# A change to a kernel

A Trainium2 kernel in raw Bass. Each change is traced through the code before it is run; then its result is given, and at the end why.

## The inputs

The reference program's inputs, by name, type and shape:

~~~text
L0_attn_x: float32 [8, 512, 128]
L0_attn_ln_g: float32 [128]
L0_attn_ln_b: float32 [128]
L0_attn_w_xproj: float32 [128, 192]
L0_attn_w_dt: float32 [64, 128]
L0_attn_b_dt: float32 [128]
L0_attn_A_log: float32 [128, 64]
L0_attn_D_ssm: float32 [128]
L0_attn_w_ssm_out: float32 [128, 128]
L0_attn_wq: float32 [128, 128]
L0_attn_wk: float32 [128, 32]
L0_attn_wv: float32 [128, 32]
L0_attn_wo: float32 [128, 128]
L0_attn_rel_bias: float32 [65, 16]
L0_attn_w_wm: float32 [128, 128]
L0_attn_b_wm: float32 [128]
L0_attn_episodic: float32 [1, 512, 16]
L0_attn_w_dc1: float32 [16, 64]
L0_attn_b_dc1: float32 [64]
L0_attn_w_dc2: float32 [64, 128]
L0_attn_b_dc2: float32 [128]
L0_attn_w_imp: float32 [128, 1]
L0_attn_b_imp: float32 [1]
L0_attn_w_conv: float32 [128, 4]
L0_attn_b_conv: float32 [128]
L0_ffn_kernel: float32 [128, 128]
L0_ffn_bias: float32 [128]
L0_ffn_a: float32 [128, 16]
L0_ffn_b: float32 [16, 128]
~~~

## The kernel

This version passes the check below. Parts that the changes do not touch are left out, as marked.

~~~python
from contextlib import ExitStack
import concourse.bass as bass
from concourse import mybir
F32 = mybir.dt.float32
BF16 = mybir.dt.bfloat16
ALU = mybir.AluOpType
ACT = mybir.ActivationFunctionType
AX = mybir.AxisListType
NB = 8
L = 512
D = 128
NT = L // 128
H, KVH, HD = 16, 4, 8
REP = H // KVH
W = 32
NBLK = L // W
HALO = W
LP = L + 2 * HALO
# ... lines 19 to 26 left out
UNITS = D // 2
GROUPS = UNITS // 4
RW_ATTN, RW_SSM, RW_CONV, RW_MEM, MEM_MIX = 0.2, 0.45, 0.15, 0.2, 0.3
ROUND = 12582912.0
RELPAD = 160
PRE = {n: i for i, n in enumerate(["xaT", "xnT", "dti", "dtpre", "B", "C", "q", "k", "v"])}
MEM = {n: i for i, n in enumerate(["es0", "conv", "es1", "pt0", "es2", "pt1", "es3", "pt2", "pt3"])}
TAIL = {n: i for i, n in enumerate(["proj", "back", "zT", "ffn"])}
N_PRE, N_MEM, N_TAIL = len(PRE), len(MEM), len(TAIL)
# ... lines 36 to 45 stand in the diff
    fam, name = JOB_AT.get(s - lag, ("", ""))
    return int(name[2]) if name[:2] == "es" else None
LN = {n: i + 1 for i, n in enumerate(
    ["stats", "aggr", "ve", "r", "vr", "vrr", "ve2", "r2", "xa", "xn"])}
N_LN = len(LN)
SP = {n: i + 1 for i, n in enumerate(
# ... lines 52 to 58 stand in the diff
N_PARTS_DMA = 24
N_PROJ = 3 + 4 + REP
N_Q_DMA = KVH * REP
N_V_DMA = 12
def hybrid_block_kernel(nc, x, ln_g, ln_b, w_xproj, w_dt, b_dt, A_log, D_ssm, w_ssm_out, wq, wk, wv,
                        wo, rel_bias, w_wm, b_wm, episodic, w_dc1, b_dc1, w_dc2, b_dc2, w_conv,
                        b_conv, ffn_w, ffn_bias, ffn_a, ffn_b, rel_dram, out):
    ctx = ExitStack()
    with ctx:
        def sb(name, shape, dt=F32):
            return ctx.enter_context(nc.sbuf_tensor(name, shape, dt))
        def sem(name):
            return ctx.enter_context(nc.semaphore(name))
        bank = [ctx.enter_context(nc.psum_tensor(f"bank{i}", [128, 512], F32)) for i in range(8)]
        dtP, uP, yP, sP, ptP, jobP = bank[0:2], bank[2:4], bank[4], bank[5], bank[6], bank[7]
        ident = sb("ident", [128, 128])
# ... lines 75 to 90 left out
        cs_id = sb("cs_id", [D, D])
# ... lines 92 to 99 left out
        A_rep = sb("A_rep", [128, UNITS])
# ... lines 101 to 120 left out
        st = sb("st", [128, NT, 6])
        mv = sb("mv", [128, NT, 2])
        ve = sb("ve", [128, NT])
        rr = sb("rr", [128, NT])
        vr = sb("vr", [128, NT])
        rr2 = sb("rr2", [128, NT])
        xa = sb("xa", [128, NT, D])
        xn = sb("xn", [128, NT, D])
        xaT = [sb(f"xaT{p}", [D, LP]) for p in range(2)]
# ... lines 130 to 137 stand in the diff
        dti, dtv, res = sp_l[0:DTR, :], sp_t, (sp_e, sp_r)
        parts = [sb(f"parts{i}", [D, 3, L], BF16) for i in range(2)]
        spread = [[sb(f"spread{i}_{p}", [96, 4, L], BF16) for p in range(2)] for i in range(2)]
        qn = sb("qn", [H * HD, L])
        v_tok = sb("v_tok", [128, NT, KVH * 32])
# ... lines 143 to 148 stand in the diff
        yT = sb("yT", [D, L])
        s_sb = sb("s_sb", [128, 2, KVH, 3 * W])
        nmax = sb("nmax", [128, 2, KVH])
        prob = sb("prob", [128, 4, KVH, 3 * W])
        psum_r = sb("psum_r", [128, 4, KVH])
        pinv = sb("pinv", [128, 4, KVH])
        probT = sb("probT", [3 * W, KVH, 128])
        ao4 = sb("ao4", [128, REP, L])
        mmx = sb("mmx", [128, NT])
        msum = sb("msum", [128, NT])
        minv = sb("minv", [128, NT])
        mprob = sb("mprob", [128, 2, SE])
        mprobT = sb("mprobT", [128, 4, L])
# ... lines 162 to 169 stand in the diff
        x1b = sb("x1b", [128, NT, D])
        st2 = sb("st2", [128, NT, 6])
        mv2 = sb("mv2", [128, NT, 2])
        vz = sb("vz", [128, NT])
        rz = sb("rz", [128, NT])
        z = sb("z", [128, NT, D])
        zT, outb = fT, x1b
        x_in = [sem(f"x_in{i}") for i in range(2)]
        w_first, w_in = sem("w_first"), sem("w_in")
# ... lines 179 to 188 left out
        exp_done, dbx_done, scan_done = sem("exp_done"), sem("dbx_done"), sem("scan_done")
# ... lines 190 to 192 left out
        pt_ready, pt_evac, pv_ready, ao_evac = sem("pt_ready"), sem("pt_evac"), sem("pv_ready"), sem("ao_evac")
        ready = {f: sem(f"{f}_job_ready") for f in "pmt"}
        done = {f: sem(f"{f}_job_done") for f in "pmt"}
        ln_step, sp_step, cv_step, l2_step = sem("ln_step"), sem("sp_step"), sem("cv_step"), sem("l2_step")
        parts_in, q_in, v_in = sem("parts_in"), sem("q_in"), sem("v_in")
        m_max, m_exp, m_inv, m_norm = sem("m_max"), sem("m_exp"), sem("m_inv"), sem("m_norm")
        out_ready, out_done = sem("out_ready"), sem("out_done")
        COUNT = {"p": N_PRE, "m": N_MEM, "t": N_TAIL}
        INDEX = {"p": PRE, "m": MEM, "t": TAIL}
        def wait(eng, s, value):
            if isinstance(value, int) and value <= 0:
                return
            eng.wait_ge(s, value)
        def job_count(fam, B, name):
            return B * COUNT[fam] + INDEX[fam][name] + 1
        def wait_job(eng, fam, B, name):
            wait(eng, ready[fam], job_count(fam, B, name))
        def run_batches(eng, front, body, tail):
            front(0, 0)
# ... lines 212 to 217 left out
        def first(B):
            return isinstance(B, int) and B == 0
        def last(B):
            return isinstance(B, int) and B == NB - 1
        INIT = {n: i + 1 for i, n in enumerate(
# ... lines 223 to 229 left out
        def _(sp):
# ... lines 231 to 257 left out
            def body(B, p):
                if not first(B):
                    store(B - 1, 1 - p)
                if not last(B):
                    front(B + 1, 1 - p)
            def front(B, p):
                wait(sp, u_ready, (B - 1) * UNITS)
                wait(sp, dt_ready, (B - 1) * UNITS)
                for i in range(2):
                    wait(sp, sp_step, B * N_SP + SP[f"lo{i}"])
                    for part in range(3):
                        for c in range(4):
                            sp.dma_start(spread[i][p][32 * part:32 * part + 32, c, :],
                                         parts[i][32 * c:32 * c + 32, part, :]).then_inc(parts_in, 16)
                wait(sp, done["p"], job_count("p", B, "q"))
                for g in range(KVH):
                    for r in range(REP):
                        h = g * REP + r
                        sp.dma_start(q4[32 * g:32 * g + HD, :, r, :],
                                     qn[h * HD:(h + 1) * HD, :].rearrange("p (n q) -> p n q", q=W)).then_inc(q_in, 16)
                wait(sp, done["p"], job_count("p", B, "v"))
                for j in range(3):
                    for m in range(4):
                        blocks = [n for n in range(NBLK) if 0 <= n - 1 + j < NBLK and (n - 1 + j) % 4 == m]
                        t0 = (blocks[0] - 1 + j) // 4
                        sp.dma_start(vw[32 * j:32 * j + 32, blocks[0]:blocks[-1] + 1:4, :, :]
                                     .rearrange("p n g h -> p n (g h)"),
                                     v_tok[32 * m:32 * m + 32, t0:t0 + len(blocks), :]).then_inc(v_in, 16)
# ... lines 286 to 289 left out
            run_batches(sp, front, body, store)
            sp.wait_ge(out_done, 16 * NB)
        @block.scalar
        def _(act):
# ... lines 294 to 326 left out
            for j in range(2):
                ins = nc.scalar.activation(A_rep[64 * j:64 * j + 64, :],
                                           jobP[64 * j:64 * j + 64, 0:D].rearrange("p (g j) -> p g j", j=2)[:, :, j],
                                           ACT.Exp)
            ins.then_inc(init, 1)
            act.wait_ge(init, INIT["A_e"])
            nc.scalar.activation(A_rep[:, :], A_rep[:, :], ACT.Copy, scale=-1.0).then_inc(init, 1)
# ... lines 334 to 336 left out
            def setup_step(s):
# ... lines 338 to 341 left out
                if s == 2:
                    act.wait_ge(init, INIT["hid"])
                    nc.scalar.activation(hidT, jobP[0:64, :], ACT.Gelu, bias=bdc1_col[:, :]).then_inc(init, 1)
                if s == 4:
                    act.wait_ge(init, INIT["dec"])
                    nc.scalar.activation(decT, jobP[:, :], ACT.Identity, bias=bdc2_col).then_inc(init, 1)
                    act.wait_ge(init, INIT["dec_c"])
                    nc.scalar.activation(decTs[:, :], decT, ACT.Copy, scale=float(D) ** -0.5).then_inc(init, 1)
                if s == 6:
                    act.wait_ge(init, INIT["dec_t"])
                    nc.scalar.activation(dec_m[:, :, :].rearrange("p c d -> p (c d)"), jobP[:, :], ACT.Copy,
                                         scale=RW_MEM * MEM_MIX).then_inc(init, 1)
                    nc.scalar.activation(wf_abs[:, :], wf[:, :], ACT.Abs).then_inc(init, 1)
# ... lines 355 to 360 left out
            def scale_xn(B):
                wait(act, ln_step, B * N_LN + LN["xa"])
                for t in range(NT):
                    ins = nc.scalar.activation(xn[:, t, :], xa[:, t, :], ACT.Copy, scale=rr2[:, t:t + 1])
                ins.then_inc(ln_step, 1)
            def pre_job(name, B, p):
                wait_job(act, "p", B, name)
                if name == "xaT":
                    ins = nc.scalar.activation(xaT[p][:, HALO:HALO + L], jobP[:, :], ACT.Copy)
                elif name == "xnT":
                    ins = nc.scalar.activation(xnT[:, :], jobP[:, :], ACT.Identity, bias=b_col, scale=g_col)
                elif name == "dti":
                    ins = nc.scalar.activation(dti[:, :], jobP[0:DTR, :], ACT.Copy)
                elif name in "BC":
                    ins = nc.scalar.activation((B2 if name == "B" else C2)[p][:, :], jobP[:, :], ACT.Copy)
                elif name == "dtpre":
                    nc.scalar.activation(sp_e[:, :], jobP[:, :], ACT.Abs, bias=bdt_col).then_inc(sp_step, 1)
                    nc.scalar.activation(sp_r[:, :], jobP[:, :], ACT.Relu, bias=bdt_col).then_inc(sp_step, 1)
                    act.wait_ge(sp_step, B * N_SP + SP["relu"])
                    act.sem_inc(done["p"], 1)
                    return
                elif name == "k":
                    for g in range(KVH):
                        ins = nc.scalar.activation(k4[32 * g:32 * g + 32, g, HALO:HALO + L],
                                                   jobP[32 * g:32 * g + 32, :], ACT.Copy)
                elif name == "v":
                    wait(act, v_in, B * 16 * N_V_DMA)
                    ins = nc.scalar.activation(v_tok[:, :, :].rearrange("p t h -> p (t h)"), jobP[:, :], ACT.Copy)
                else:
                    wait(act, q_in, B * 16 * N_Q_DMA)
                    ins = nc.scalar.activation(qn[:, :], jobP[:, :], ACT.Copy, scale=float(HD) ** -0.5)
                ins.then_inc(done["p"], 1)
            def softplus_logs(B):
                nc.scalar.activation(sp_e[:, :], sp_e[:, :], ACT.Exp, scale=-1.0).then_inc(sp_step, 1)
                act.wait_ge(sp_step, B * N_SP + SP["exp"])
                nc.scalar.activation(sp_l[:, :], sp_e[:, :], ACT.Ln, bias=1.0).then_inc(sp_step, 1)
            def high_parts(B):
                wait(act, parts_in, B * 16 * N_PARTS_DMA)
                wait(act, sp_step, B * N_SP + SP["u"])
                for i, v in enumerate((dtv, uv)):
# ... lines 401 to 404 left out
                    nc.scalar.activation(parts[i][:, 1, :], res[i][:, :], ACT.Copy).then_inc(sp_step, 1)
            def front(B, p):
                scale_xn(B)
                for name in ("xaT", "xnT", "dti", "dtpre"):
                    pre_job(name, B, p)
                softplus_logs(B)
                for name in ("B", "C"):
                    pre_job(name, B, p)
                high_parts(B)
# ... lines 414 to 424 stand in the diff
                wait(act, ready["t"], B * N_TAIL)
                nc.scalar.activation(yT[:, :], yP[:, :], ACT.Copy).then_inc(y_evac, 1)
            def probabilities(B, k, half):
                if half == 0:
                    wait(act, s_max, B * NBLK + k + 1)
                    wait(act, pt_ready, B * NBLK + k - 3)
                for g in (2 * half, 2 * half + 1):
                    ins = nc.scalar.activation(prob[:, k % 4, g, :], s_sb[:, k % 2, g, :], ACT.Exp,
                                               bias=nmax[:, k % 2, g:g + 1], accum_out=psum_r[:, k % 4, g:g + 1])
                if half == 1:
                    ins.then_inc(p_exp, 1)
            def probT_copy(B, k):
                wait(act, pt_ready, B * NBLK + k + 1)
                wait(act, pv_ready, B * NBLK + k)
                nc.scalar.activation(probT[:, :, :].rearrange("p g t -> p (g t)"), ptP[0:3 * W, :], ACT.Copy) \
                    .then_inc(pt_evac, 1)
            def ao_copy(B, k):
                wait(act, pv_ready, B * NBLK + k + 1)
                if k == 0:
                    wait(act, ready["t"], B * N_TAIL - N_TAIL + 1)
                nc.scalar.activation(ao4[:, :, k * W:(k + 1) * W],
                                     ptP[:, 0:128].rearrange("p (r q) -> p r q", r=REP), ACT.Copy).then_inc(ao_evac, 1)
            def mem_exp(B, t):
# ... lines 448 to 450 left out
                ins = nc.scalar.activation(mprob[:, t % 2, :], jobP[:, :], ACT.Exp, bias=mmx[:, t:t + 1],
# ... lines 452 to 454 left out
                act.sem_inc(done["m"], 1)
            def memT_copy(B, t):
                wait_job(act, "m", B, f"pt{t}")
                if t == 0:
                    wait(act, ready["t"], B * N_TAIL - N_TAIL + 1)
                nc.scalar.activation(mprobT[:, :, t * 128:(t + 1) * 128],
                                     jobP[:, :].rearrange("p (c t) -> p c t", c=4), ACT.Copy).then_inc(done["m"], 1)
            def conv_bias(B):
                wait_job(act, "m", B, "conv")
# ... lines 464 to 481 stand in the diff
            def zT_copy(B):
                wait_job(act, "t", B, "zT")
                nc.scalar.activation(zT[:, :], jobP[:, :], ACT.Copy).then_inc(done["t"], 1)
            def empty_job(fam, name, B, p):
                if fam == "p":
                    if not last(B):
                        pre_job(name, B + 1, 1 - p)
                elif name == "zT":
                    if not first(B):
                        zT_copy(B - 1)
                elif name == "conv":
                    conv_bias(B)
                elif name[:2] == "pt":
# ... lines 495 to 501 stand in the diff
                        if s == 5:
                            y_copy(B - 1)
                        if s == 10:
                            proj_copy(B - 1)
                    for half in range(2):
                        k = block_at(s, EXP_LAG[half])
                        if k is not None:
                            probabilities(B, k, half)
                    k = block_at(s, PT_LAG)
                    if k is not None:
                        probT_copy(B, k)
                    k = block_at(s, PV_LAG)
                    if k is not None:
                        ao_copy(B, k)
                    t = memory_tile_at(s, 2)
                    if t is not None:
# ... lines 518 to 529 stand in the diff
                        if s == 34:
                            high_parts(B + 1)
                        if s == 39:
                            mid_parts(B + 1)
            def tail(B, p):
                y_copy(B)
                proj_copy(B)
                zT_copy(B)
            run_batches(act, front, body, tail)
        @block.tensor
        def _(pe):
            mm = nc.tensor.matmul
            def transposes(srcs, rows, step):
                for c, src in enumerate(srcs):
                    ins = nc.tensor.transpose(jobP[0:rows, c * step:(c + 1) * step], src, ident[:, :])
# ... lines 545 to 547 left out
            nc.tensor.transpose(jobP[:, 0:D], alog2[:, :, :].rearrange("p j n -> p (j n)"), ident[:, :]).then_inc(init, 1)
            pe.wait_ge(init, INIT["A_n"])
            nc.tensor.transpose(jobP[0:H, 0:2 * W + 1], rel_raw[:, :], ident[0:2 * W + 1, 0:2 * W + 1]).then_inc(init, 1)
# ... lines 551 to 554 left out
            def setup_step(s):
# ... lines 556 to 568 left out
                if s == 8:
                    pe.wait_ge(init, INIT["w_max"])
                    nc.tensor.transpose(jobP[0:1, 0:D], wmax[:, :], ident[:, :]).then_inc(init, 1)
# ... lines 572 to 574 left out
                if s == 12:
                    pe.wait_ge(init, INIT["w_q3"])
                    nc.tensor.transpose(jobP[0:RANK, 0:D], fa[:, :], ident[:, :]).then_inc(init, 1)
# ... lines 578 to 588 left out
            def filled(ins, fam, B, name):
                ins.then_inc(ready[fam], 1)
                before[0] = (fam, B, name)
            def pre_job(name, B, p):
                fill("p", B, name)
                if name == "xaT":
                    wait(pe, ln_step, B * N_LN + LN["xa"])
                    ins = transposes([xa[:, t, :] for t in range(NT)], 128, 128)
                elif name == "xnT":
                    wait(pe, ln_step, B * N_LN + LN["xn"])
                    ins = transposes([xn[:, t, :] for t in range(NT)], 128, 128)
                elif name == "dti":
                    wait(pe, done["p"], job_count("p", B, "xnT"))
                    ins = mm(jobP[0:DTR, :], w_dti[:, :], xnT[:, :], start=True, stop=True)
                elif name == "dtpre":
                    wait(pe, done["p"], job_count("p", B, "dti"))
                    ins = mm(jobP[:, :], w_dt_s[:, :], dti[:, :], start=True, stop=True)
                elif name in "BC":
                    w = w_B2 if name == "B" else w_C2
                    ins = mm(jobP[:, :], w[:, :, :].rearrange("d j n -> d (j n)"), xnT[:, :], start=True, stop=True)
                elif name == "k":
                    ins = mm(jobP[:, :], wk_p[:, :, :].rearrange("d g h -> d (g h)"), xaT[p][:, HALO:HALO + L],
                             start=True, stop=True)
                elif name == "v":
                    for t in range(NT):
                        ins = mm(jobP[:, t * 128:(t + 1) * 128], xaT[p][:, HALO + t * 128:HALO + (t + 1) * 128],
                                 wv_p[:, :, :].rearrange("d g h -> d (g h)"), start=True, stop=True)
# ... lines 616 to 636 stand in the diff
                wait(pe, y_evac, B)
                mm(yP[:, :], ddiag[:, :], xaT[p][:, HALO:HALO + L], start=True, stop=False,
                   skip_group_check=True).then_inc(y_started, 1)
            def reduce_group(B, i):
                wait(pe, prod_done, B * UNITS + 4 * i + 4)
                for q in range(4):
                    ins = mm(yP[32 * q:32 * q + 32, :], sel_red[:, i, :], prod[:, (i % 2) * 4 + q, :], start=False,
                             stop=(i == GROUPS - 1), skip_group_check=True)
                ins.then_inc(red_done, 1)
            def scores(B, p, k):
# ... lines 647 to 649 left out
                wait(pe, s_biased, B * NBLK + k)
                mm(sP[:, 0:KVH * 3 * W], q4[:, k, :, :].rearrange("p r q -> p (r q)"), k4[:, :, k * W:k * W + 3 * W],
                   start=True, stop=True).then_inc(s_ready, 1)
            def prob_transposes(B, k):
                wait(pe, p_norm, B * NBLK + k + 1)
                wait(pe, ao_evac, B * NBLK + k)
                for g in range(KVH):
                    ins = nc.tensor.transpose(ptP[0:3 * W, g * 128:(g + 1) * 128], prob[:, k % 4, g, :], ident[:, :])
                ins.then_inc(pt_ready, 1)
            def values(B, p, k):
                if k == 0:
                    wait(pe, v_in, (B + 1) * 16 * N_V_DMA)
                wait(pe, pt_evac, B * NBLK + k + 1)
# ... lines 663 to 665 left out
            def conv_tap(B, p, tap):
# ... lines 667 to 669 left out
                ins = mm(jobP[:, :], convdiag[:, tap, :], xaT[p][:, o:o + L], start=(tap == 0), stop=(tap == TAPS - 1))
# ... lines 671 to 683 left out
            def project(B, p, n):
                if n == 0:
                    fill("t", B, "proj")
                    ins = mm(jobP[:, :], w_x[:, :], xaT[p][:, HALO:HALO + L], start=True, stop=False)
                elif n == 1:
                    wait(pe, cv_step, (B + 1) * N_CV)
                    ins = mm(jobP[:, :], cs_id[:, :], cs[:, :], start=False, stop=False)
                elif n < 6:
                    wait(pe, done["m"], job_count("m", B, "pt3"))
                    ins = mm(jobP[:, :], dec_m[:, n - 2, :], mprobT[:, n - 2, :], start=False, stop=False)
                elif n < 10:
                    wait(pe, ao_evac, (B + 1) * NBLK)
# ... lines 696 to 700 left out
            def tail_job(name, B, p):
# ... lines 702 to 705 left out
                elif name == "zT":
                    wait(pe, l2_step, B * N_L2 + L2["z"])
                    ins = transposes([z[:, t, :] for t in range(NT)], 128, 128)
                else:
                    wait(pe, done["t"], job_count("t", B, "zT"))
                    for t in range(NT):
                        ins = mm(jobP[:, t * D:(t + 1) * D], zT[:, t * 128:(t + 1) * 128], W2[:, :], start=True,
                                 stop=True)
                filled(ins, "t", B, name)
# ... lines 715 to 725 stand in the diff
                        if s == 3:
                            reduce_group(B - 1, GROUPS - 1)
                        if s < N_PROJ:
                            project(B - 1, 1 - p, s)
                    if s == 6:
                        y_start(B, p)
                    if s >= 7 and s % 4 == 3:
                        reduce_group(B, (s - 7) // 4)
                    k = block_at(s, 0)
                    if k is not None:
                        scores(B, p, k)
                    k = block_at(s, PT_LAG)
                    if k is not None:
                        prob_transposes(B, k)
                    k = block_at(s, PV_LAG)
# ... lines 741 to 745 left out
                    if fam == "t" and not first(B):
                        tail_job(name, B - 1, 1 - p)
                    if fam == "p" and not last(B):
                        pre_job(name, B + 1, 1 - p)
# ... lines 750 to 757 left out
            run_batches(pe, front, body, tail)
        @block.vector
        def _(dve):
# ... lines 761 to 764 left out
            v.tensor_copy(wk_p[:, :, 0:HD], wk_raw[:, :, :]).then_inc(w_padded, 1)
            def setup_step(s):
                if s == 0:
                    dve.wait_ge(bias_in, 16 * 3 * REP)
                    v.memset(bias3[:, 0, :, 0:W], MASKED)
                    v.memset(bias3[:, 2, :, 2 * W:3 * W], MASKED).then_inc(bias_done, 1)
                    dve.wait_ge(bias_done, 1)
                if s == 2:
                    dve.wait_ge(w_in, 16 * N_W_DMA)
# ... lines 774 to 780 stand in the diff
                        ins = v.tensor_scalar(convdiag[:, k, :], ident[:, :], wconv_s[:, k:k + 1], None, ALU.mult)
                    ins.then_inc(w_scaled, 1)
                if s == 6:
                    dve.wait_ge(init, INIT["w_abs"])
                    v.tensor_reduce(wmax[:, :], wf_abs[:, :], AX.X, ALU.max).then_inc(init, 1)
                if s == 8:
                    dve.wait_ge(init, INIT["w_maxt"])
                    v.tensor_reduce(wmax1[:, :], jobP[0:1, 0:D], AX.X, ALU.max).then_inc(init, 1)
                if s == 10:
# ... lines 790 to 792 left out
                    v.tensor_scalar(wsc[:, 1:2], wsc[:, 3:4], 7.0, None, ALU.mult)
                    v.tensor_scalar(wsc[:, 2:3], wsc[:, 0:1], 1.0 / 7.0, None, ALU.mult).then_inc(init, 1)
                    dve.wait_ge(init, INIT["w_s"])
                    v.tensor_scalar(wf_abs[:, :], wf[:, :], wsc[:, 1:2], ROUND, ALU.mult, ALU.add).then_inc(init, 1)
# ... lines 797 to 799 left out
                    v.tensor_scalar(wf_abs[:, :], wf_abs[:, :], -8.0, wsc[:, 2:3], ALU.max, ALU.mult).then_inc(init, 1)
                if s == 13:
                    dve.wait_ge(init, INIT["ab"])
                    v.tensor_tensor(W2[:, :], wf_abs[:, :], jobP[:, 0:D], ALU.add).then_inc(init, 1)
            def ln_stats(B):
                dve.wait_ge(x_in[0], 16)
                if not first(B):
# ... lines 807 to 812 left out
            def ln_aggr(B):
# ... lines 814 to 817 left out
                v.tensor_scalar(ve[:, :], mv[:, :, 1], EPS, None, ALU.add).then_inc(ln_step, 1)
# ... lines 819 to 822 left out
            def ln_apply(B):
                dve.wait_ge(ln_step, B * N_LN + LN["r2"])
                for t in range(NT):
                    ins = v.tensor_scalar(xa[:, t, :], xin(B)[:, t, :], mv[:, t, 0:1], rr[:, t:t + 1], ALU.subtract,
                                          ALU.mult)
                ins.then_inc(ln_step, 1)
            def softplus_rounding(B):
                dve.wait_ge(sp_step, B * N_SP + SP["ln"])
                v.tensor_scalar(sp_t[:, :], sp_e[:, :], 1.0, 1.0, ALU.add, ALU.subtract).then_inc(sp_step, 1)
            def front(B, p):
                ln_stats(B)
                ln_stats_there(B)
                ln_aggr(B)
                ln_apply(B)
                softplus_rounding(B)
            def unit_input(B, p, s):
                if s == 0:
                    wait(dve, done["p"], job_count("p", B, "C"))
                wait(dve, u_ready, B * UNITS + s + 1)
                wait(dve, scan_done, B * UNITS + s - 1)
                v.tensor_tensor(dbx[:, s % 2, :], uP[s % 2][:, :], B2[p][:, :], ALU.mult).then_inc(dbx_done, 1)
            def unit_scan(B, s):
# ... lines 845 to 851 stand in the diff
                wait(dve, s_ready, B * NBLK + k + 1)
                wait(dve, p_exp, B * NBLK + k - 1)
                v.tensor_tensor(s_sb[:, k % 2, :, :], sP[:, 0:KVH * 3 * W].rearrange("p (g k) -> p g k", g=KVH),
                                bias3[:, row, :, :], ALU.add).then_inc(s_biased, 1)
                dve.wait_ge(s_biased, B * NBLK + k + 1)
                v.tensor_reduce(nmax[:, k % 2, :], s_sb[:, k % 2, :, :], AX.X, ALU.max, negate=True).then_inc(s_max, 1)
            def inverse_sums(B, k):
                wait(dve, p_exp, B * NBLK + k + 1)
                wait(dve, p_norm, B * NBLK + k - 3)
                v.reciprocal(pinv[:, k % 4, :], psum_r[:, k % 4, :]).then_inc(p_inv, 1)
            def mem_max(B, t):
                wait_job(dve, "m", B, f"es{t}")
                v.tensor_reduce(mmx[:, t:t + 1], jobP[:, :], AX.X, ALU.max, negate=True).then_inc(m_max, 1)
            def mem_norm(B, t):
                wait(dve, m_exp, B * NT + t + 1)
                v.reciprocal(minv[:, t:t + 1], msum[:, t:t + 1]).then_inc(m_inv, 1)
# ... lines 868 to 873 stand in the diff
                    .then_inc(l2_step, 1)
                dve.wait_ge(l2_step, B * N_L2 + L2["x1"])
                dve.sem_inc(done["t"], 1)
                for t in range(NT):
                    ins = v.bn_stats(st2[:, t, :], x1[:, t, :])
                ins.then_inc(l2_step, 1)
            def stats2_there(B):
                dve.wait_ge(l2_step, B * N_L2 + L2["stats"])
            def aggr2(B):
# ... lines 883 to 886 left out
                v.tensor_scalar(vz[:, :], mv2[:, :, 1], EPS, None, ALU.add).then_inc(l2_step, 1)
            def normalise2(B):
                wait(dve, l2_step, B * N_L2 + L2["r"])
                for t in range(NT):
                    ins = v.tensor_scalar(z[:, t, :], x1[:, t, :], mv2[:, t, 0:1], rz[:, t:t + 1], ALU.subtract,
                                          ALU.mult)
                ins.then_inc(l2_step, 1)
            def output(B):
                wait_job(dve, "t", B, "ffn")
                wait(dve, l2_step, B * N_L2 + L2["x1b"])
                wait(dve, out_done, B * 16)
                v.tensor_tensor(outb[:, :, :], jobP[:, :].rearrange("p (t d) -> p t d", t=NT), x1b[:, :, :], ALU.add) \
                    .then_inc(out_ready, 1)
                dve.wait_ge(out_ready, B + 1)
# ... lines 901 to 942 stand in the diff
                unit_scan(B, UNITS - 1)
            def tail(B, p):
                residual(B)
                stats2_there(B)
                aggr2(B)
                normalise2(B)
                output(B)
            run_batches(dve, front, body, tail)
        @block.gpsimd
        def _(pool):
            g = nc.gpsimd
            g.memset(wo_p[:, :, :], 0.0).then_inc(const_ready, 1)
            g.memset(ident[:, :], 0.0)
# ... lines 956 to 965 left out
            g.affine_select(out=ident[:, :], in_=ident[:, :], compare_op=ALU.not_equal, fill=1.0, base=0,
# ... lines 967 to 984 left out
            for p in range(2):
                g.memset(xaT[p][:, 0:HALO], 0.0)
                ins = g.memset(xaT[p][:, HALO + L:LP], 0.0)
            ins.then_inc(const_ready, 2)
            def ln_root_step(B, n):
                o, a, b, op = ((rr, ve[:, :], mhalf, ALU.pow), (vr, mv[:, :, 1], rr, ALU.mult),
                               (vr, vr[:, :], rr, ALU.mult), (vr, vr[:, :], eps_t, ALU.add),
                               (rr2, vr[:, :], mhalf, ALU.pow))[n]
                wait(pool, ln_step, B * N_LN + LN["ve"] + n)
                g.tensor_tensor(o[:, :], a, b[:, :], op).then_inc(ln_step, 1)
            def softplus_step(B, name):
                steps = {"t2": (sp_t, sp_e, sp_t, ALU.subtract),
                         "t3": (sp_l, sp_l, sp_t, ALU.add),
                         "dt": (dtv, sp_l, sp_r, ALU.add),
                         "u": (uv, dtv, xnT, ALU.mult)}
# ... lines 1000 to 1012 left out
            def front(B, p):
                for n in range(5):
                    ln_root_step(B, n)
                for name in ("t2", "t3", "dt", "u"):
                    softplus_step(B, name)
                for name in ("r0", "r1", "lo0", "lo1"):
                    part_step(B, name)
            def unit_product(B, p, s):
                wait(pool, scan_done, B * UNITS + s + 1)
                if s % 4 == 0:
                    wait(pool, red_done, B * GROUPS + s // 4 - 1)
                g.tensor_tensor(prod[:, s % 8, :], hst[:, s % 4, :], C2[p][:, :], ALU.mult).then_inc(prod_done, 1)
            def prob_norm(B, k):
                wait(pool, p_inv, B * NBLK + k + 1)
# ... lines 1027 to 1039 stand in the diff
            def add_bias(B):
                wait(pool, l2_step, B * N_L2 + L2["z"])
                wait(pool, out_done, B * 16)
                g.tensor_tensor(x1b[:, :, :], x1[:, :, :], biasrep[:, :].unsqueeze(1).to_broadcast([128, NT, D]),
                                ALU.add).then_inc(l2_step, 1)
            SP_AT = {26: "t2", 27: "t3", 28: "dt", 29: "u"}
            PART_AT = {33: "r0", 34: "r1", 39: "lo0", 40: "lo1"}
            def body(B, p):
                for s in range(UNITS):
                    unit_product(B, p, s)
# ... lines 1050 to 1067 stand in the diff
                            part_step(B + 1, PART_AT[s])
            def tail(B, p):
                root2(B)
                add_bias(B)
            run_batches(pool, front, body, tail)
_INS = ["L0_attn_x", "L0_attn_ln_g", "L0_attn_ln_b", "L0_attn_w_xproj", "L0_attn_w_dt", "L0_attn_b_dt",
        "L0_attn_A_log", "L0_attn_D_ssm", "L0_attn_w_ssm_out", "L0_attn_wq", "L0_attn_wk", "L0_attn_wv",
        "L0_attn_wo", "L0_attn_rel_bias", "L0_attn_w_wm", "L0_attn_b_wm", "L0_attn_episodic", "L0_attn_w_dc1",
        "L0_attn_b_dc1", "L0_attn_w_dc2", "L0_attn_b_dc2", "L0_attn_w_conv", "L0_attn_b_conv", "L0_ffn_kernel",
        "L0_ffn_bias", "L0_ffn_a", "L0_ffn_b"]
def kernel(**inputs):
# ... lines 1079 to 1089 left out
    out = nc.dram_tensor("out_0_dram", (NB, L, D), F32, kind="ExternalOutput").ap()
# ... lines 1091 to 1093 left out
~~~

## The check

Each version is built for the chip and then run in the instruction-level simulator with its race detector on. The run must end, and the outputs must be finite and agree with the reference within bounds. A version can fail by a data race, a semaphore race, a deadlock, NaN or inf, wrong values, a read of memory that it has not written, or a refusal by the build. The simulator fills memory that was never written with NaN and refuses most reads of bytes that still belong to an earlier tile.

## Change 1, to the kernel above

~~~diff
--- before.py
+++ after.py
@@ -36,10 +36,11 @@
 JOB_AT = {12: ("t", "back"), 14: ("p", "xaT"), 16: ("p", "xnT"), 18: ("t", "zT"), 20: ("t", "ffn"),
           22: ("p", "dti"), 24: ("p", "dtpre"), 26: ("p", "B"), 28: ("p", "C"), 30: ("m", "es0"),
           36: ("m", "conv"), 38: ("m", "es1"), 41: ("m", "pt0"), 43: ("m", "es2"), 46: ("m", "pt1"),
-          48: ("m", "es3"), 51: ("m", "pt2"), 53: ("p", "q"), 55: ("m", "pt3"), 58: ("p", "k"),
-          63: ("p", "v")}
+          48: ("m", "es3"), 51: ("m", "pt2"), 53: ("p", "q"), 55: ("m", "pt3"), 57: ("p", "k"),
+          60: ("p", "v")}
 SCORES_AT = {1 + 17 * k // 5: k for k in range(NBLK)}
-EXP_LAG, INV_LAG, NORM_LAG, PT_LAG, PV_LAG = (2, 3), 3, 3, 8, 10
+BIAS_LAG, EXP_LAG, INV_LAG, NORM_LAG, PT_LAG, PV_LAG = 1, (2, 3), 4, 4, 9, 11
+AHEAD = 2
 def block_at(s, lag):
     return SCORES_AT.get(s - lag)
 def memory_tile_at(s, lag):
@@ -52,7 +53,7 @@
     ["abs", "relu", "exp", "ln", "t1", "t2", "t3", "dt", "u", "hi0", "hi1", "r0", "r1", "mid0",
      "mid1", "lo0", "lo1"])}
 N_SP = len(SP)
-CV = {n: i + 1 for i, n in enumerate(["v", "abs", "exp", "ln", "relu", "sum", "sig", "cs"])}
+CV = {n: i + 1 for i, n in enumerate(["v", "tanh", "cs"])}
 N_CV = len(CV)
 L2 = {n: i + 1 for i, n in enumerate(["x1", "stats", "aggr", "ve", "r", "z", "x1b"])}
 N_L2 = len(L2)
@@ -130,8 +131,7 @@
         xnT = sb("xnT", [D, L])
         B2 = [sb(f"B2_{p}", [128, L]) for p in range(2)]
         C2 = [sb(f"C2_{p}", [128, L]) for p in range(2)]
-        sp_e = sb("sp_e", [D, L])
-        sp_r = sb("sp_r", [D, L])
+        sp_e, sp_r = (t[:, :, :].rearrange("p t d -> p (t d)") for t in (xn, xa))
         sp_l = sb("sp_l", [D, L])
         sp_t = sb("sp_t", [D, L])
         uv = sb("uv", [D, L])
@@ -143,6 +143,7 @@
         q4 = sb("q4", [128, NBLK, REP, W])
         k4 = sb("k4", [128, KVH, LP])
         vw = sb("vw", [3 * W, NBLK, KVH, 32])
+        dA = sb("dA", [128, 4, L])
         dbx = sb("dbx", [128, 2, L])
         hst = sb("hst", [128, 4, L])
         prod = sb("prod", [128, 8, L])
@@ -162,8 +163,6 @@
         epiT, hidT, decT = mprobT[0:CD, 0, :], mprobT[0:64, 1, :], mprobT[:, 2, :]
         cv_v = sb("cv_v", [D, L])
         cv_a = sb("cv_a", [D, L])
-        cv_l = sb("cv_l", [D, L])
-        cv_m = sb("cv_m", [D, L])
         cs = sb("cs", [D, L])
         fT = sb("fT", [D, L])
         x1 = sb("x1", [128, NT, D])
@@ -414,11 +413,14 @@
                 mid_parts(B)
                 for name in ("q", "k", "v"):
                     pre_job(name, B, p)
+                for s in range(AHEAD):
+                    unit_exp(B, s)
             def unit_exp(B, s):
                 i, q = divmod(s, 4)
                 wait(act, dt_ready, B * UNITS + s + 1)
+                wait(act, scan_done, B * UNITS + s - 3)
                 g = GROUPS * q + i
-                nc.scalar.activation(dtP[s % 2][:, :], dtP[s % 2][:, :], ACT.Exp, scale=A_rep[:, g:g + 1]) \
+                nc.scalar.activation(dA[:, s % 4, :], dtP[s % 2][:, :], ACT.Exp, scale=A_rep[:, g:g + 1]) \
                     .then_inc(exp_done, 1)
             def y_copy(B):
                 wait(act, red_done, (B + 1) * GROUPS)
@@ -464,18 +466,8 @@
                 nc.scalar.activation(cv_v[:, :], jobP[:, :], ACT.Identity, bias=bconv_col).then_inc(cv_step, 1)
                 act.wait_ge(cv_step, B * N_CV + CV["v"])
                 act.sem_inc(done["m"], 1)
-            def conv_logs(B, s):
-                if s == 37:
-                    nc.scalar.activation(cv_a[:, :], cv_v[:, :], ACT.Abs).then_inc(cv_step, 1)
-                    act.wait_ge(cv_step, B * N_CV + CV["abs"])
-                    nc.scalar.activation(cv_a[:, :], cv_a[:, :], ACT.Exp, scale=-1.0).then_inc(cv_step, 1)
-                else:
-                    act.wait_ge(cv_step, B * N_CV + CV["exp"])
-                    nc.scalar.activation(cv_l[:, :], cv_a[:, :], ACT.Ln, bias=1.0).then_inc(cv_step, 1)
-                    nc.scalar.activation(cv_m[:, :], cv_v[:, :], ACT.Relu, scale=-1.0).then_inc(cv_step, 1)
-            def conv_sigmoid(B):
-                wait(act, cv_step, B * N_CV + CV["sum"])
-                nc.scalar.activation(cv_a[:, :], cv_l[:, :], ACT.Exp, scale=-1.0).then_inc(cv_step, 1)
+            def conv_tanh(B):
+                nc.scalar.activation(cv_a[:, :], cv_v[:, :], ACT.Tanh, scale=0.5).then_inc(cv_step, 1)
             def proj_copy(B):
                 wait_job(act, "t", B, "proj")
                 nc.scalar.activation(fT[:, :], jobP[:, :], ACT.Identity, bias=bwm_s[:, :]).then_inc(done["t"], 1)
@@ -495,7 +487,10 @@
                     memT_copy(B, int(name[2]))
             def body(B, p):
                 for s in range(UNITS):
-                    unit_exp(B, s)
+                    if s + AHEAD < UNITS:
+                        unit_exp(B, s + AHEAD)
+                    elif not last(B):
+                        unit_exp(B + 1, s + AHEAD - UNITS)
                     if first(B):
                         setup_step(s)
                     else:
@@ -518,12 +513,10 @@
                         mem_exp(B, t)
                     if s in JOB_AT:
                         empty_job(*JOB_AT[s], B, p)
-                    if s in (37, 38):
-                        conv_logs(B, s)
-                    if s == 43:
-                        conv_sigmoid(B)
+                    if s == 37:
+                        conv_tanh(B)
                     if not last(B):
-                        if s == 11:
+                        if s == 13:
                             scale_xn(B + 1)
                         if s == 25:
                             softplus_logs(B + 1)
@@ -616,21 +609,24 @@
                 else:
                     ins = mm(jobP[:, :], wq_s[:, :], xaT[p][:, HALO:HALO + L], start=True, stop=True)
                 filled(ins, "p", B, name)
-            def front(B, p):
-                for name in PRE:
-                    pre_job(name, B, p)
             def unit_u(B, p, s):
                 i, q = divmod(s, 4)
-                if s == 0:
-                    wait(pe, parts_in, (B + 1) * 16 * N_PARTS_DMA)
                 wait(pe, dbx_done, B * UNITS + s - 1)
                 mm(uP[s % 2][:, :], sel_bc[:, i, :, :].rearrange("k j n -> k (j n)"), spread[1][p][:, q, :],
                    start=True, stop=True).then_inc(u_ready, 1)
             def unit_dt(B, p, s):
                 i, q = divmod(s, 4)
-                wait(pe, scan_done, B * UNITS + s - 1)
+                if s == 0:
+                    wait(pe, parts_in, (B + 1) * 16 * N_PARTS_DMA)
+                wait(pe, exp_done, B * UNITS + s - 1)
                 mm(dtP[s % 2][:, :], sel_bc[:, i, :, :].rearrange("k j n -> k (j n)"), spread[0][p][:, q, :],
                    start=True, stop=True).then_inc(dt_ready, 1)
+            def front(B, p):
+                for name in PRE:
+                    pre_job(name, B, p)
+                for s in range(AHEAD):
+                    unit_dt(B, p, s)
+                unit_u(B, p, 0)
             def y_start(B, p):
                 if first(B):
                     pe.wait_ge(w_scaled, 1)
@@ -715,11 +711,14 @@
             def body(B, p):
                 before[0] = ("p", B, "v")
                 for s in range(UNITS):
-                    if s == 0:
-                        unit_u(B, p, 0)
+                    if s + AHEAD < UNITS:
+                        unit_dt(B, p, s + AHEAD)
+                    elif not last(B):
+                        unit_dt(B + 1, 1 - p, s + AHEAD - UNITS)
                     if s < UNITS - 1:
                         unit_u(B, p, s + 1)
-                    unit_dt(B, p, s)
+                    elif not last(B):
+                        unit_u(B + 1, 1 - p, 0)
                     if first(B):
                         setup_step(s)
                     else:
@@ -774,7 +773,7 @@
                     v.tensor_scalar(wo_p[:, :, :], wo_p[:, :, :], RW_ATTN, None, ALU.mult)
                     v.tensor_scalar(w_ssm[:, :], w_ssm[:, :], RW_SSM, None, ALU.mult)
                     v.scalar_tensor_tensor(w_x[:, :], w_x[:, :], RW_MEM, ident[:, :], ALU.mult, ALU.add)
-                    v.tensor_scalar(cs_id[:, :], ident[:, :], RW_CONV, None, ALU.mult)
+                    v.tensor_scalar(cs_id[:, :], ident[:, :], 0.5 * RW_CONV, None, ALU.mult)
                     v.tensor_scalar(bwm_s[:, :], bwm_col, RW_MEM, None, ALU.mult)
                     v.tensor_scalar(ddiag[:, :], ident[:, :], dssm_col, None, ALU.mult).then_inc(w_scaled, 1)
                     for k in range(TAPS):
@@ -845,7 +844,7 @@
                 wait(dve, exp_done, B * UNITS + s + 1)
                 wait(dve, dbx_done, B * UNITS + s + 1)
                 wait(dve, prod_done, B * UNITS + s - 3)
-                v.tensor_tensor_scan(hst[:, s % 4, :], dtP[s % 2][:, :], dbx[:, s % 2, :], 0.0, ALU.mult,
+                v.tensor_tensor_scan(hst[:, s % 4, :], dA[:, s % 4, :], dbx[:, s % 2, :], 0.0, ALU.mult,
                                      ALU.add).then_inc(scan_done, 1)
             def bias_and_max(B, k):
                 row = 0 if k == 0 else 2 if k == NBLK - 1 else 1
@@ -868,6 +867,10 @@
                 dve.wait_ge(m_inv, B * NT + t + 1)
                 v.tensor_scalar(mprob[:, t % 2, :], mprob[:, t % 2, :], minv[:, t:t + 1], None, ALU.mult) \
                     .then_inc(m_norm, 1)
+            def conv_gate(B):
+                wait(dve, cv_step, B * N_CV + CV["tanh"])
+                wait(dve, ready["t"], B * N_TAIL - N_TAIL + 1)
+                v.scalar_tensor_tensor(cs[:, :], cv_a[:, :], 1.0, cv_v[:, :], ALU.add, ALU.mult).then_inc(cv_step, 1)
             def residual(B):
                 wait_job(dve, "t", B, "back")
                 v.tensor_tensor(x1[:, :, :], jobP[:, :].rearrange("p (t d) -> p t d", t=NT), xin(B), ALU.add) \
@@ -901,42 +904,44 @@
                 dve.sem_inc(done["t"], 1)
             def body(B, p):
                 for s in range(UNITS):
-                    if s == 2 and not last(B):
+                    if s == 4 and not last(B):
                         ln_stats_there(B + 1)
-                    if s == 13 and not first(B):
+                    if s == 14 and not first(B):
                         stats2_there(B - 1)
                     unit_input(B, p, s)
                     if s >= 1:
                         unit_scan(B, s - 1)
                     if first(B):
                         setup_step(s)
-                    k = block_at(s, 0)
+                    k = block_at(s, BIAS_LAG)
                     if k is not None:
                         bias_and_max(B, k)
                     k = block_at(s, INV_LAG)
                     if k is not None:
                         inverse_sums(B, k)
-                    t = memory_tile_at(s, 0)
+                    t = memory_tile_at(s, 1)
                     if t is not None:
                         mem_max(B, t)
                     t = memory_tile_at(s, 3)
                     if t is not None:
                         mem_norm(B, t)
+                    if s == 40:
+                        conv_gate(B)
                     if not first(B):
-                        if s == 12:
+                        if s == 13:
                             residual(B - 1)
-                        if s == 13:
+                        if s == 14:
                             aggr2(B - 1)
-                        if s == 15:
+                        if s == 16:
                             normalise2(B - 1)
                         if s == 20:
                             output(B - 1)
                     if not last(B):
-                        if s == 1:
+                        if s == 3:
                             ln_stats(B + 1)
-                        if s == 2:
+                        if s == 4:
                             ln_aggr(B + 1)
-                        if s == 9:
+                        if s == 11:
                             ln_apply(B + 1)
                         if s == 26:
                             softplus_rounding(B + 1)
@@ -1027,13 +1032,6 @@
                 g.tensor_tensor(prob[:, k % 4, :, :], prob[:, k % 4, :, :],
                                 pinv[:, k % 4, :].unsqueeze(2).to_broadcast([128, KVH, 3 * W]), ALU.mult) \
                     .then_inc(p_norm, 1)
-            def conv_sum(B):
-                wait(pool, cv_step, B * N_CV + CV["relu"])
-                g.tensor_tensor(cv_l[:, :], cv_l[:, :], cv_m[:, :], ALU.add).then_inc(cv_step, 1)
-            def conv_product(B):
-                wait(pool, cv_step, B * N_CV + CV["sig"])
-                wait(pool, ready["t"], B * N_TAIL - N_TAIL + 1)
-                g.tensor_tensor(cs[:, :], cv_v[:, :], cv_a[:, :], ALU.mult).then_inc(cv_step, 1)
             def root2(B):
                 wait(pool, l2_step, B * N_L2 + L2["ve"])
                 g.tensor_tensor(rz[:, :], vz[:, :], mhalf[:, :], ALU.pow).then_inc(l2_step, 1)
@@ -1050,18 +1048,14 @@
                     k = block_at(s, NORM_LAG)
                     if k is not None:
                         prob_norm(B, k)
-                    if s == 38:
-                        conv_sum(B)
-                    if s == 43:
-                        conv_product(B)
                     if not first(B):
                         if s == 12:
                             root2(B - 1)
                         if s == 16:
                             add_bias(B - 1)
                     if not last(B):
-                        if 1 <= s < 6:
-                            ln_root_step(B + 1, s - 1)
+                        if 2 <= s < 7:
+                            ln_root_step(B + 1, s - 2)
                         if s in SP_AT:
                             softplus_step(B + 1, SP_AT[s])
                         if s in PART_AT:
~~~

### Trace

1. Hunks in order.
- JOB_AT moves k 58→57 and v 63→60. The lags become BIAS 1, INV 4, NORM 4, PT 9, PV 11, and AHEAD = 2 is new.
- CV shrinks to v, tanh, cs.
- sp_e and sp_r become views of xn and xa. dA [128,4,512] is new. cv_l and cv_m go.
- ACT: unit_exp writes dA and runs two units ahead, conv_tanh replaces conv_logs and conv_sigmoid, and scale_xn moves to s=13.
- PE: unit_dt runs two ahead. The parts_in wait moves to unit_dt. unit_u(B+1,0) goes to s=63.
- DVE: cs_id is halved, the scan reads dA, conv_gate is new at s=40, and the bias, memory and layer-norm slots shift.
- Pool: conv_sum and conv_product go, and the root steps shift by one.

2. Space: dA adds 4·512·4 = 8192 B per partition. The four removed [128,512] F32 tensors free 4·2048 = 8192 B. The net is zero.

3. dtP and dA rings. Does unit_dt(s) overwrite a bank still being read? It waits `exp_done, B * UNITS + s - 1`. For s=2 that is one exp, so exp(0) has left bank 0. For s=63 it is 62, so exp(61) has left bank 1. unit_exp(s) waits `scan_done, B * UNITS + s - 3`. At s=4 that is 1, so scan(0) has released dA slot 0. The scan of s waits exp_done s+1. Both rings are guarded.

4. Deadlock from the look-ahead? PE at body s issues unit_dt(s+2), which needs exp(s), issued by ACT at body s-2. ACT's exp(s+2) needs scan(s-2), issued by DVE at body s-1. At s=62 unit_dt(B+1,0) waits parts_in, (B+2)·16·24. That rests on lo1 from Pool at s=40 and mid parts from ACT at s=39. SP's front(B+1) issues those DMAs before it waits on q and v, so no cycle appears. unit_u(B+1,0) waits dbx_done (B+1)·64-1, which releases uP[0] after unit 62.

5. Is spread[p] rewritten too early? SP's front(B+1) waits u_ready and dt_ready at B·64, meaning every unit of batch B-1 has read that parity. Issuing B's first units early only raises the counts for B. The wait still implies all of B-1.

6. The aliases sp_e=xn and sp_r=xa. ACT's dtpre writes both after `wait_job(act, "p", B, name)`. The ready count for dtpre comes after PE's xaT and xnT transposes. The xnT job waited on LN["xn"], so scale_xn's reads are finished too. In the other direction, ln_apply(B+1) writes xa at DVE s=11 of body B. By then DVE has waited exp_done for unit 0 of B. That follows dt_ready, parts_in and SP's sp_step waits on lo0 and lo1, the last steps of the split. scale_xn follows ln_apply through LN["xa"]. The aliases hold.

7. Convolution. v·sigmoid(v) = 0.5·v·(1+tanh(v/2)). The gate computes (cv_a + 1)·cv_v and cs_id carries `0.5 * RW_CONV`, so the value is preserved. Three increments match N_CV=3. conv_bias waits on v before conv_tanh reads cv_v. The gate waits tanh, and waits ready["t"] at 4B-3, so the previous projection has read cs. The scalar_tensor_tensor operands are three SBUF tensors starting at partition 0, which is legal. project(B) waits cv_step before batch B+1's conv job on PE, so cv_a and cv_v are not rewritten early.

8. Attention rings with the new lags. Scores fall at 1 + 17k//5: k=0 at 1, k=7 at 24, k=14 at 48, k=15 at 52. PT(15) lands on 61 and PV(15) on 63, the last trip, so every block still runs. prob slot k%4 waits pt_ready k-3. s_sb waits p_exp k-1. sP waits s_biased k. ptP alternates through ao_evac and pt_evac. All are count-guarded.

9. Next-batch writes into single-buffered q4, k4 and vw. q4: the q job is on PE at 53, after scores(15) at 52. The Trainium skill's tensor-engine page says matmuls complete in program order, so ready for q implies scores(15) is done, and the DMA waits done q. k4: job k at 57 is likewise after 52. Both are covered.

10. Is vw still read when batch B+1's v is loaded? The write is SP's `vw[32 * j:32 * j + 32, blocks[0]:blocks[-1] + 1:4, :, :]` after `wait(sp, done["p"], job_count("p", B, "v"))`. The reader is values(B, p, k), which waits v_in for its batch at k=0. Its matmul lines are left out, but that wait and the v_in increments on the vw DMAs tie it to vw. Before the change, values(15) ran at 52+10 = 62 and job v at 63, so ready v followed the read on PE. Now values(15) runs at 63 and job v at 60.

11. Following batch 0: PE at s=60 computes v for batch 1. ACT at s=60 waits ready v and v_in = 192 (the old v_tok loads done), copies v_tok and increments done. SP, already past its q wait, starts the vw DMAs. Block n=15 is written by j=0 (source block 14, m=2) and j=1 (source block 15, m=3), partitions 0 to 63. Does any wait imply values(0,15)? ACT's ao_copy(14) at s=59 waits pv_ready 15, which covers values(14) only. SP's other waits are u_ready and dt_ready at 0, sp_step, and done q. None depends on pv_ready 16. PE, meanwhile, holds values(15) behind unit_dt(1,0) at s=62 and behind pt_evac 16. Nothing orders the DMA write against that read.

12. Remaining slots. residual at 13 follows job back at 12. Pool's root2 at 12 waits DVE's aggr2 at 14, whose scan(13) needs only products 0 to 9. Pool's root step at 2 waits DVE's ln_aggr at 4, whose scan(3) needs product 0 at most. Neither cycles.

13. Weighing: the rings, aliases and arithmetic close. The vw block 15 overwrite is unordered on every schedule, in every batch but the last, starting with batch 0. Wrong values could follow from it, but the race detector should report the unordered DMA write and PE read first. The forecast is a data race on vw.

Verdict before the run: it fails with a data race (chance of passing: 4 in 100).

### Result

The version failed with a data race.

~~~text
RaceCondition: Single-core race (core 0)
READ(vw) without proper synchronization with prior op WRITE(vw) that updates v_in to 240, but this READ only waited on v_in >= 192. The prior op is SDMA packets on HWDGE queue of SP (qSPDynamicHW) engines 0,1,2,3,4,5,6,7,8,9,10,11,12,13,14,15 (#127 on engine 0).
Prior Instruction I-189 :  SP DMACopy out=[dt.float32@vw_set+384:[[2048, 32], [512, 4], [1, 128]]] in=[dt.float32@v_tok_set+32768:[[512, 32], [128, 4], [1, 128]]] queue=qSPDynamicHW mode=Copy oob_is_err=True cce_op=AluOpType.bypass single_packet=False ant_dge_precooked=False  update:S[v_in]+=16
Current Instruction I-3387 :  PE Matmult wait:S[pt_evac]>=16 out=[dt.float32@bank6_set:[[512, 32], [1, 128]]] in=[dt.float32@probT_set:[[512, 96], [1, 128]], dt.float32@vw_set+1920:[[2048, 96], [1, 32]]] start_tensor_calc=True stop_tensor_calc=True tile_size=(128, 32) tile_position=(0, 0) 
~~~

## Trying a fix

Steps 10 and 11 found this. The write to 240 is batch 1's third vw DMA (192 + 3·16; j=0, m=2, blocks 3, 7, 11, 15); the read at vw+1920 is values(0,15), block 15, behind pt_evac 16. SP needs a pv_ready wait.

~~~diff
--- before.py
+++ after.py
@@ -276,4 +276,5 @@
                                      qn[h * HD:(h + 1) * HD, :].rearrange("p (n q) -> p n q", q=W)).then_inc(q_in, 16)
                 wait(sp, done["p"], job_count("p", B, "v"))
+                wait(sp, pv_ready, B * NBLK)
                 for j in range(3):
                     for m in range(4):
~~~

For batch 1 SP now waits pv_ready 16, so block 15 is read before any vw DMA starts, and job v stays at 60. Batch 0 skips the wait. values(15) needs nothing that SP issues afterwards, so no cycle arises, and the next pv_ready increment follows the new v_in. The left-out increment likely sits on the last matmul of values. A hidden fault in batch 1's overlap remains the main risk. Chance of passing: 87 in 100.

The patched version passed the check.

The run confirms that SP's `pv_ready` wait orders block 15's read before the `vw` DMAs; the patched version was not run on a chip. This cures the fault. It orders more than the fault needs: it holds all 12 DMAs, though only two write block 15, and the blocks up to 14 are read on PE before job v at 60. The matmuls and the ACT copy of job v keep slot 60. Where `pv_ready` is incremented is not printed, so the try inferred it.

## Why change 1 failed

Bytes of a tensor with one buffer may be rewritten only after their last reader has finished. Before the change, PE order supplied this: `values` of block 15 at 62 preceded job v at 63. The Trainium skill's TensorE page says matmuls complete in program order, so ready v implied the read. With job v at 60 and that read at 63 it no longer does. On a chip the DMA could replace block 15 before the read, as the engines and DMA synchronize only through semaphores; not run.

The trace in hindsight. The forecast was right. Step 11 decided it, and its slots recount: 1 + 17·14//5 + 11 = 59 for block 14 and 1 + 17·15//5 + 11 = 63 for block 15. Step 10 tied the left-out matmul in `values` to `vw` by inference; the message settles it with the operand it names. Step 12's order claims, and the closures of the dtP, dA and alias steps, gain no full test from the failing result; the patched version, which keeps those lines, passed with them.

To carry over. When slots or lags in a software pipeline move, recheck each buffer that a later batch rewrites: the last reader of the rewritten bytes must still be ordered before the write, for example, where the reader is compute, through an earlier place in the in-order queue of the job whose completion releases that write, or through a wait or an explicit drain that covers the reader.
